# A change to a kernel

A Trainium2 kernel in raw Bass. Each change is traced through the code before it is run; then its result is given, and at the end why.

## The inputs

The reference program's inputs, by name, type and shape:

~~~text
L0_attn_x: float32 [16, 512, 256]
L0_attn_w_qkv: float32 [768, 256]
L0_attn_b_qkv: float32 [768]
L0_attn_w_proj: float32 [256, 256]
L0_attn_b_proj: float32 [256]
L0_attn_pos_independent: float32 [64, 2]
L0_ffn_kernel: bfloat16 [256, 256]
L0_ffn_input_scale: float32 [1]
L0_ffn_kernel_scale: float32 [1]
L0_ffn_bias: bfloat16 [256]
~~~

## The kernel

This version passes the check below. Parts that the changes do not touch are left out, as marked.

~~~python
import itertools
from contextlib import ExitStack
import numpy as np
import concourse.bass as bass
from concourse import mybir
P = 128
B, T, C = 16, 512, 256
H, HD = 16, 16
TT = T // P
CT = C // P
G = 4
HU = H // G
BASE = 2500
EPS = 1e-5
PAIRS = H // 2
ROWS = 4
SLOTS = 12
CHUNKS = 12
ROW = G * SLOTS
WJ = [T - P * j for j in range(TT)]
LAST_SLOT = [3, 7, 11]
QUERY_TILES = [(3,)] * 4 + [(2,)] * 4 + [(1, 0)] * 4
PV_AT = [(1, 0), (2, 3), (3, 3), (0, 0)]
PV_REST_AT = {0: (1, 3), 3: (0, 3)}
MT_AT, FIRST_MT_AT = [(0, 3), (1, 3), (2, 3), (3, 3)], (0, 2)
QK_AT = [(0, 6), (0, 9), (1, 6), (1, 9)]
V_AT = [(2, 6), (2, 9)]
FF_AT = [(2, 0), (2, 0)]
PJ_AT = [(3, 0), (3, 6)]
T_AT = (3, 9)
OUT_AT = 4
FIRST_MT_OUT_AT = (0, 3)
MAX_AT, FIRST_MAX_AT = 2, (0, 1)
QK_HI_AT, QK_LO_AT = [(0, 6), (0, 9), (1, 6), (1, 9)], [(0, 7), (0, 10), (1, 7), (1, 10)]
V_OUT_AT = [(2, 6), (2, 9)]
AH_AT = [(2, 2), (2, 3)]
FF_OUT_AT = [(2, 0), (2, 1)]
RESULT_AT = [(3, 1), (3, 6)]
NORM_AT = [(3, 1), (3, 3), (3, 4), (3, 6)]
XH_AT = [(3, 9), (3, 10)]
XL_AT = [(3, 9), (0, 2)]
INVERT_AT, LAST_INVERT_AT = (0, 8), (2, 11)
LAST_DENOMINATORS_AT, LAST_INVERSES_AT = (3, 7), (3, 9)
STATS_AT, AGGR_AT = [(1, 3), (1, 3), (1, 6), (1, 6)], (1, 7)
MAGIC_AT, FIRST_MAGIC_AT = [(2, 1), (2, 2), (2, 3)], [(0, 1), (0, 3), (0, 4)]
FIRST_CHUNKS = [0, 1, 4, 5, 8, 9, 2, 3, 6, 7, 10, 11]
KINDS = ("PV", "MT", "QK", "V", "FF", "PJ", "T")
ORDER = [(KINDS[kind], i) for _, kind, i in sorted((at, kind, i) for kind, ats in enumerate(
    (PV_AT, MT_AT, QK_AT, V_AT, FF_AT, PJ_AT, [T_AT, T_AT])) for i, at in enumerate(ats))]
assert len(ORDER) % 2 == 0
MISC_BANK = {job: n % 2 for n, job in enumerate(ORDER)}
MASKED = -1.0e30
LEAST = -3.0e38
Q_HI, K_HI = slice(0, 2), slice(0, 3, 2)
Q_LO, K_LO = 2, 1
# ... lines 56 to 62 left out
ALU = mybir.AluOpType
ACT = mybir.ActivationFunctionType
AX_X = mybir.AxisListType.X
AX_XY = mybir.AxisListType.XY
def due(jobs, g, k, lag=0):
    return [i for i, (jg, jk) in enumerate(jobs) if SLOTS * jg + jk == SLOTS * g + k - lag]
def position_tables():
    dim = C // 2
    freqs = (1.0 / BASE ** (np.arange(dim, dtype=np.float64) / dim))[: dim - C // 4].astype(np.float32)
    angle = np.arange(T, dtype=np.float64)[None, :] * freqs.astype(np.float64)[:, None]
    c, s = np.cos(angle).reshape(8, 8, T), np.sin(angle).reshape(8, 8, T)
    q = np.concatenate([c, s], axis=1).reshape(P, T)
    k = np.concatenate([c - s, c + s], axis=1).reshape(P, T)
    return [a.reshape(4, 32, T).swapaxes(0, 1).reshape(P, T).astype(np.float32) for a in (q, k)]
def build(nc, x, w_qkv, b_qkv, w_proj, b_proj, pos, ffn_w, s_in, s_k, ffn_b, feat_q, feat_k, out):
    with ExitStack() as ctx:
        def sb(name, shape, dt):
            return ctx.enter_context(nc.sbuf_tensor(name, shape, dt))
        def ps(name, shape):
            return ctx.enter_context(nc.psum_tensor(name, shape, F32))
        def sem(name):
            return ctx.enter_context(nc.semaphore(name))
        STK = sb("stacks", [P, PAIRS, 2, T], F32R)
        EXT = sb("low_features", [P, PAIRS // 2, 2, T], F32R)
        PROBS = sb("probs", [P, HU * (T + sum(WJ))], F32)
        X = sb("x_ring", [P, 4, TT, C], F32)
        XN = sb("xn", [P, TT, C], F32)
        XH = sb("xnT_hi", [P, CT, T], F32R)
        XL = sb("xnT_lo", [P, CT, T], F32R)
        QKP = sb("qk_parts", [P, 2, ROWS, 2, T], F32R)
        VA = sb("v_ones", [P, TT, H, HD, 2], F32)
        VS = sb("v_rows", [P, TT, C], F32)
        OT = sb("out_T", [P, T], F32)
        AS = sb("attn", [P, 2, CT, T], F32)
        DEN = sb("denominators", [P, T // 8], F32)
        RT = sb("last_inverses_T", [P, 2, TT * HU], F32)
        RTX = sb("last_inverses_T_wide", [P, 2, TT * HU, HD], F32)
        RDEN = sb("denominators_inv", [P, T // 8], F32)
        AH = sb("attn_hi", [P, CT, T], F32R)
        AL = sb("attn_lo", [P, CT, T], F32R)
        XB = sb("xnT_bf16", [P, CT, T], BF16)
        QZ = sb("quant_work", [P, 2, CT, T], F32)
        QT, QM = QZ[:, 0], QZ[:, 1]
        QE = XN[:, :, :].rearrange("p t c -> p (t c)").rearrange("p (a n) -> p a n", n=T)
        XQ = sb("xq", [P, CT, T], BF16)
        Y1 = XB[:, :, :].rearrange("p a n -> p (a n)").rearrange("p (t c) -> p t c", c=C)
        MX = sb("row_max", [P, 2, 72], F32)
        MTS = sb("neg_max_T", [HU * 2 * TT, 2, P], F32R)
        ST6 = sb("bn_six", [P, TT, 6], F32)
        MV = sb("mean_var", [P, TT, 2], F32)
        VE = sb("var_eps", [P, TT], F32)
        RSTD = sb("rstd", [P, TT], F32)
        NH = sb("neg_half", [P, TT], F32)
        NM = sb("neg_mean", [P, TT], F32)
        NMR = sb("neg_mean_rstd", [P, TT], F32)
        WH = sb("w_qkvT_hi", [P, CT, 3 * C], F32R)
        WL = sb("w_qkvT_lo", [P, CT, 3 * C], F32R)
        PH = sb("w_projT_hi", [P, CT, C], F32R)
        PL = sb("w_projT_lo", [P, CT, C], F32R)
        KQ = sb("ffn_w_q", [P, CT, C], BF16)
        IDF = sb("ident_f32", [P, P], F32)
        NID = sb("neg_ident_f32", [P, P], F32)
        CMQ = sb("causal_mask_q", [P, T], BF16)
        BQ = sb("b_qkv", [P, 6], F32)
        BP = sb("b_proj", [P, C], F32)
        BF = sb("b_ffn", [P, C], BF16)
        SC = sb("ffn_scales", [P, 5], F32)
        POS = sb("pos_col", [P, 1], F32)
        HEAD = sb("same_head", [P, P], F32)
        ROWC = sb("rows_of_head", [P, 4], F32)
        CSUM = sb("const_bias", [P, 2], F32)
        CPART = sb("const_bias_parts", [P, 5, 2], F32)
        CLO = sb("const_bias_hi", [P, 2], F32R)
        RB = QE
        slabs = PROBS[:, :].rearrange("p (s n) -> p s n", n=T)
        w_raw = slabs[:, 0:3, :].rearrange("p s n -> p (s n)").rearrange("p (m c) -> p m c", c=C)
        wp_raw = AS[:, 0, 0, :].rearrange("p (b c) -> p b c", c=C)
        fq_raw, fk_raw = AS[:, 1, 0, :], AS[:, 1, 1, :]
        kt, ke, km = slabs[:, 4, :], slabs[:, 5, :], slabs[:, 6, :]
# ... lines 142 to 144 left out
        SB_ = [ps(f"score_{i}", [P, 512]) for i in "abc"]
        STB = [ps(f"scoreT_{i}", [P, 512]) for i in "abc"]
        MBS = [ps("misc_a", [P, 512]), ps("misc_b", [P, 512])]
# ... lines 148 to 150 left out
        bq_scaled = sem("q_bias_scaled")
        bp_ready = sem("v_bias_projected")
        bp_made = sem("biases_added")
        first_pair = sem("first_pair_loaded")
        rows_made = sem("head_rows_made")
# ... lines 156 to 163 left out
        feat_raw = sem("features_loaded_raw")
        setup_T = sem("setup_transposed")
        setup_hi = sem("setup_hi_written")
        setup_lo = sem("setup_lo_written")
# ... lines 168 to 234 left out
        def probs(g, j):
            if j == 0:
                o, w, at = HU * T * (g % 2), T, slice(0, T)
            elif j == 1:
                o, w, at = 2 * HU * T, WJ[1], slice(0, WJ[1])
            else:
                o, w, at = 2 * HU * T + HU * WJ[1], WJ[2] + WJ[3], slice(0, WJ[2]) if j == 2 else slice(WJ[2], WJ[2] + WJ[3])
            return PROBS[:, o:o + HU * w].rearrange("p (h n) -> p h n", h=HU)[:, :, at]
        def by_pairs(a):
            return a.rearrange("p (i j) -> p j i", j=4)
        def pair_rows(u):
            return slice(u % 4, P, 4)
        def head_rows(h):
            return slice(64 * (h % 2) + h // 2, 64 * (h % 2) + 64, 4)
        def qk_part(m, part):
            at = ((Q_HI, Q_LO), (K_HI, K_LO))[m % 2][part]
            return QKP[:, m // 2, at, m % 2, :]
        def misc_of(kind, i):
            return MBS[MISC_BANK[kind, i]]
        def probs_slot(g, k):
            if k < 8:
                return probs(g, k // 4)[:, k % 4, :]
            o = 2 * HU * T + HU * WJ[1] + (WJ[2] + WJ[3]) * (k % 4)
            return PROBS[:, o:o + WJ[2] + WJ[3]]
        def rows_of(h):
            return slice(64 * (h % 2), 64 * (h % 2) + 64), h // 2
        def max_rows(g, h):
            o, u = 64 * (h % 2), (HU * g + h) // 2
            if g < 2:
                return EXT[o + 32:o + 34, u, 0, :].bitcast(F32)
            return STK[o + 11:o + 16:4, u, 0, :].bitcast(F32)
        def send_max(eng, g, heads=range(HU)):
            for h in heads:
                eng.dma_start(max_rows(g, h), MTS[2 * TT * h:2 * TT * h + 2 * TT, g % 2, :].bitcast(F32)) \
                    .then_inc(max_loaded[g], 16)
        def wait_alone(eng, always, *pairs):
            held = [(s, v if isinstance(v, int) else eng.compute_val(v)) for s, v in pairs]
            eng.wait_ge(*always)
            for s, v in held:
                eng.wait_ge(s, v)
        def send_attn(eng, b, g):
            r = 64 * (g % 2)
            eng.dma_start(attn_row(b)[r:r + HU * HD, g // 2, :], OT[0:P:2, :]).then_inc(ot_stored[g % 2], 16)
            eng.dma_start(DEN[32 * g:32 * g + 32, :], OT[1:P:2 * HD, :]).then_inc(den_loaded[g % 2], 16)
        def store_last(eng, t):
            eng.wait_ge(out_ready, 2 * B + t + 1)
            eng.dma_start(out[B - 1:B, P * t:P * t + P, :].rearrange("o p c -> p (o c)"), x_slot(B - 1)[:, t, :]) \
                .then_inc(out_stored, 16)
        recips = nc.dram_tensor("recips", (H, T), F32, kind="Internal").ap()
        def attn_row(b):
            return AS[:, bass.ds(b % 2, 1), :, :].rearrange("p o a n -> p (o a) n")
        def x_slot(b):
            return X[:, bass.ds(b % 4, 1), :, :].rearrange("p o t c -> p (o t) c")
        block = ctx.enter_context(nc.Block())
        @block.sync
        def _(sp):
            def load_x(b):
                sp.dma_start(x_slot(b), x[bass.ds(b, 1), :, :].rearrange("o (t p) c -> p (o t) c", p=P)) \
                    .then_inc(x_loaded, 16)
            def load_stack(b, g):
                for u in (2 * g, 2 * g + 1):
                    sp.dma_start(STK[:, u, :, :].bitcast(F32), QKP[pair_rows(u), u // 4, :, :, :].bitcast(F32)) \
                        .then_inc(stack_loaded[g], 16)
            def load_max(b, g):
                sp.wait_ge(mts_ready, 4 * b + g + 1)
                send_max(sp, g)
            def regroup(b, g, early):
                if g == 0 and not early:
                    wait_alone(sp, (w_loaded, 16), (al_ready, b), (rc_ready, b), (ot_ready, 4 * b + g + 1))
                else:
                    sp.wait_ge(ot_ready, 4 * b + g + 1)
                send_attn(sp, b, g)
            def store_recips(b):
                wait_alone(sp, (w_loaded, 16), (rc_ready, b + 1), (rb_loaded, 32 * (b + 1)))
                sp.dma_start(recips.rearrange("h (e j) -> (h e) j", e=8), RDEN[:, :]).then_inc(rc_stored, 16)
            def spread_recips(b, last):
                if not last:
                    wait_alone(sp, (w_loaded, 16), (rc_stored, 16 * (b + 1)), (t_ready, 2 * (b + 3)))
                else:
                    sp.wait_ge(rc_stored, 16 * (b + 1))
                    sp.wait_ge(qm_done, 2 * B)
                for ct in range(CT):
                    src = recips[8 * ct:8 * ct + 8, :].unsqueeze(1).broadcast_to([8, HD, T])
                    sp.dma_start(RB[:, ct, :], src).then_inc(rb_loaded, 16)
            def first_heads_recips():
                sp.wait_ge(rc_ready, B)
                sp.wait_ge(rb_loaded, 32 * B)
                sp.dma_start(recips[0:8, :].rearrange("h (e j) -> (h e) j", e=8), RDEN[0:64, :]).then_inc(rc_stored, 16)
                sp.wait_ge(rc_stored, 16 * B)
                sp.wait_ge(div_done, B - 1)
                sp.dma_start(RB[:, 0, :], recips[0:8, :].unsqueeze(1).broadcast_to([8, HD, T])).then_inc(rb_loaded, 16)
# ... lines 326 to 335 left out
            sp.dma_start(SC[:, 1:2], s_k.partition_broadcast(P)).then_inc(small_loaded, 16)
            sp.dma_start(BP[:, :], b_proj.partition_broadcast(P)).then_inc(small_loaded, 16)
            sp.dma_start(BF[:, :], ffn_b.partition_broadcast(P)).then_inc(small_loaded, 16)
            sp.dma_start(wp_raw, w_proj.rearrange("(m p) c -> p m c", p=P)).then_inc(small_loaded, 16)
            sp.dma_start(kern_raw, ffn_w.rearrange("(m p) c -> p m c", p=P)).then_inc(small_loaded, 16)
            sp.wait_ge(x_loaded, 16)
            load_x(1)
            def load_low_features(g):
                for h in range(HU * g, HU * g + HU):
                    o = 64 * (h % 2)
                    sp.dma_start(EXT[o:o + 32, h // 2, :, :].bitcast(F32),
                                 ext_raw[head_rows(h), :, :, :].bitcast(F32)).then_inc(feat_loaded[g], 16)
# ... lines 348 to 362 left out
            def store_out(b):
                sp.wait_ge(out_ready, 2 * (b + 1))
                sp.dma_start(out[bass.ds(b - 1, 1), :, :].rearrange("o (t p) c -> p (o t) c", p=P),
                             x_slot(b + 3)).then_inc(out_stored, 16)
# ... lines 367 to 412 left out
            sp.wait_ge(out_stored, 16 * (B + 4))
        @block.tensor
        def _(pe):
            mm = nc.tensor.matmul
            bank_read = [None, None]
            def done(kind, i, b):
                return {"V": (vs_ready, 2 * b + i + 3), "T": (xl_ready, 2 * b + i + 5),
                        "QK": (ql_ready, 4 * b + i + 5), "FF": (y1_ready, 2 * b + i + 1),
                        "PV": (ot_ready, 4 * b + (i + 1) % G), "PJ": (out_ready, 2 * b + i + 1), "MT": (mts_ready, 4 * b + i + 2)}[kind]
            def misc(kind, i, b):
                n = MISC_BANK[kind, i]
                if bank_read[n]:
                    pe.wait_ge(*bank_read[n])
                bank_read[n] = done(kind, i, b)
                return MBS[n]
            def split3(o, a, b_, n):
                (ah, al), (bh, bl) = a, b_
                for ct in range(CT):
                    for i, (l, r) in enumerate(((ah, bh), (ah, bl), (al, bh))):
                        last = mm(o, l(ct), r(ct), start=(ct == 0 and i == 0), stop=(ct == CT - 1 and i == 2))
                return last
            def job_T(b, ct):
                if ct == 0:
                    pe.wait_ge(xn_ready, TT * (b + 1))
                bank = misc("T", ct, b - 2)
                for t in range(TT):
                    last = nc.tensor.transpose(bank[:, P * t:P * t + P], XN[:, t, P * ct:P * ct + P], IDF[:, :])
                last.then_inc(t_ready, 1)
            def job_QK(b, m):
                col = P * [0, 2, 1, 3][m]
                if m == 0:
                    pe.wait_ge(xl_ready, 2 * (b + 1))
                bank = misc("QK", m, b - 1)
                split3(bank[:, :], (lambda ct: WH[:, ct, col:col + P], lambda ct: WL[:, ct, col:col + P]),
                       (lambda ct: XH[:, ct, :], lambda ct: XL[:, ct, :]), T).then_inc(qk_ready, 1)
            def by_tokens(bank, i, ah, al, bh, bl):
                for t in (2 * i, 2 * i + 1):
                    o = bank[:, C * (t % 2):C * (t % 2) + C]
                    last = split3(o, (lambda ct: ah[:, ct, P * t:P * t + P], lambda ct: al[:, ct, P * t:P * t + P]),
                                  (bh, bl), C)
                return last
            def job_V(b, i):
                by_tokens(misc("V", i, b - 1), i, XH, XL, lambda ct: WH[:, ct, 2 * C:3 * C], lambda ct: WL[:, ct, 2 * C:3 * C]) \
                    .then_inc(v_ready, 1)
            def job_PJ(b, i):
                if i == 0:
                    pe.wait_ge(al_ready, b + 2)
                by_tokens(misc("PJ", i, b + 1), i, AH, AL, lambda ct: PH[:, ct, :], lambda ct: PL[:, ct, :]).then_inc(pj_ready, 1)
            def job_FF(b, i):
                if i == 0:
                    pe.wait_ge(xq_ready, b + 1)
                    pe.wait_ge(kq_made, 1)
                bank = misc("FF", i, b)
                for t in (2 * i, 2 * i + 1):
                    for ct in range(CT):
                        last = mm(bank[:, C * (t % 2):C * (t % 2) + C], XQ[:, ct, P * t:P * t + P], KQ[:, ct, :],
                                  start=(ct == 0), stop=(ct == CT - 1))
                last.then_inc(ff_ready, 1)
            def job_MT(b, g):
                pe.wait_ge(mh_done, 4 * b + g + 1)
                bank = misc("MT", (g - 1) % G, b if g else b - 1)
                for part, ident in enumerate((IDF, NID)):
                    last = mm(bank[0:HU * 2 * TT, 0:P], MX[:, g % 2, 32 * part:32 * part + 32], ident[:, :],
                              start=(part == 0), stop=(part == 1))
                last.then_inc(mt_ready, 1)
            def scores(b, g, c, n=None):
                early = n is not None
                n = CHUNKS * g + c if n is None else n
                rows, u = rows_of(HU * g + (c % 4 ^ 1))
                if c == 0 and not early:
                    pe.wait_ge(stack_loaded[g], 32 * (b + 1))
                if n >= 3 or not early:
                    pe.wait_ge(max_done, ROW * b + n - 2)
                o = 0
                for qt in QUERY_TILES[c]:
                    w = P * (qt + 1)
                    last = mm(SB_[n % 3][:, o:o + w], STK[rows, u, 0, P * qt:P * qt + P], STK[rows, u, 1, 0:w],
                              start=True, stop=True)
                    o += w
                    if qt == QUERY_TILES[c][-1]:
                        last.then_inc(s_ready, 1)
                    yield
            def scores_T(b, g, k, first):
# ... lines 496 to 505 left out
                for j in tiles:
                    bank = STB[n % 3][:, o:o + WJ[j]]
                    o += WJ[j]
                    last = mm(bank, STK[rows, u, 1, P * j:P * j + P], STK[rows, u, 0, P * j:T], start=True, stop=(g >= 2))
# ... lines 510 to 516 left out
            def in_turn(*streams):
                streams = list(streams)
                while streams:
                    streams = [x for x in streams if next(x, streams) is not streams]
            def pv(b, g, tiles, then):
                if 0 in tiles:
                    if g == 0:
                        pe.wait_ge(va_ready, b + 1)
                    misc("PV", g, b if g < 3 else b + 1)
                elif then and g < 3:
                    job_MT(*then)
                bank = misc_of("PV", g)
# ... lines 529 to 541 left out
            def warm(n, bank):
                for _ in range(n):
                    mm(bank[:, :], CMQ[:, 0:P], CMQ[:, :], start=True, stop=True)
# ... lines 545 to 547 left out
            for ct in range(CT):
                for m in range(4):
                    last = nc.tensor.transpose(by_pairs(SB_[ct][:, P * m:P * m + P]), w_raw[:, m, P * ct:P * ct + P], IDF[:, :])
                last.then_inc(setup_T, 1)
            warm(7, STB[2])
            banks = [misc("T", ct, -2) for ct in range(CT)]
            for t in range(TT):
                pe.wait_ge(xn_ready, t + 1)
                for ct in range(CT):
                    last = nc.tensor.transpose(banks[ct][:, P * t:P * t + P], XN[:, t, P * ct:P * ct + P], IDF[:, :])
                    if t == TT - 1:
                        last.then_inc(t_ready, 1)
            pe.wait_ge(head_made, 3)
            pe.wait_ge(feat_raw, 48)
            mm(STB[1][:, 0:2], HEAD[:, :], POS[:, 0:1].broadcast_to([P, 2]), start=True, stop=True).then_inc(csum_ready, 1)
            warm(8, STB[2])
            pe.wait_ge(setup_lo, 2)
            for m in range(2):
                pe.wait_ge(xb_ready, m + 1)
                job_QK(0, m)
            pe.wait_ge(wv_loaded, 16)
            for ct in range(CT):
                for m in range(2):
                    last = nc.tensor.transpose(SB_[2][:, C * ct + P * m:C * ct + P * m + P],
                                               w_raw[:, 4 + m, P * ct:P * ct + P], IDF[:, :])
            last.then_inc(setup_T, 1)
            pe.wait_ge(small_loaded, 16 * 7)
            pe.wait_ge(csum_copied, 1)
            for m in (2, 3):
                job_QK(0, m)
            pe.wait_ge(setup_lo, 3)
            def project_bias():
                pe.wait_ge(setup_lo, 4)
                pe.wait_ge(bq_scaled, 1)
                for ct in range(CT):
                    for i, w in enumerate((PH, PL)):
                        last = mm(STB[0][:, 0:C], BQ[:, 4 + ct:5 + ct].broadcast_to([P, P]), w[:, ct, :].bitcast(F32),
                                  start=(ct == 0 and i == 0), stop=(ct == CT - 1 and i == 1))
                last.then_inc(bp_ready, 1)
            def warm_halves(n):
                for _ in range(n):
                    for half, bank in ((slice(0, 64), STB[2]), (slice(64, P), STB[1])):
                        mm(bank[:, :], STK[half, 0, 1, 0:P], STK[half, 0, 0, :], start=True, stop=True)
            job_V(0, 0)
            pe.wait_ge(first_pair, 16)
            for n, c in enumerate(FIRST_CHUNKS):
                if n == CHUNKS // 2:
                    pe.wait_ge(stack_loaded[0], 32)
                in_turn(scores(0, 0, c, n))
                if n == 5:
                    job_V(0, 1)
                else:
                    warm_halves(1)
            for ct in range(CT):
                for m in range(2):
                    last = nc.tensor.transpose(STB[0][:, C * ct + P * m:C * ct + P * m + P], wp_raw[:, m, P * ct:P * ct + P],
                                               IDF[:, :])
            last.then_inc(setup_T, 1)
            warm_halves(2)
            pe.wait_ge(ident_steps, 8)
            job_MT(0, 0)
            for c in range(CHUNKS):
                in_turn(scores(0, 1, c))
                if c == 2:
                    for ct in range(CT):
                        job_T(1, ct)
                elif c == 8:
                    project_bias()
                else:
                    warm_halves(1)
            pe.wait_ge(consts_made, 4)
            pe.wait_ge(bp_made, 1)
            def last_denominators(g):
                pe.wait_ge(ot_ready, 4 * (B - 1) + g + 1)
                for t in range(TT):
                    o = HU * (TT * (g - 2) + t)
                    last = mm(SB_[2][:, o:o + HU], OT[:, P * t:P * t + P], IDF[:, 1:P:2 * HD], start=True, stop=True)
                last.then_inc(lt_ready, 1)
            def last_inverses(g):
                r = 64 * (g % 2)
                pe.wait_ge(lw_ready, g - 1)
                for t in range(TT):
                    last = mm(SB_[0][r:r + 64, P * t:P * t + P], RTX[:, g - 2, HU * t:HU * t + HU, :].rearrange("p h d -> p (h d)"),
                              IDF[:, :], start=True, stop=True)
                last.then_inc(ly_ready, 1)
            def body(b, first, last, more):
                if not first and not last:
                    for n in range(2):
                        job = [x for x in ORDER if MISC_BANK[x] == n][-1]
                        bank_read[n] = done(*job, b - 1)
                for g in range(G):
                    nb, ng = (b, g + 2) if g < 2 else (b + 1, g - 2)
                    ahead = not (last and g >= 2)
                    for k in range(SLOTS):
# ... lines 642 to 659 left out
                        if not last:
                            for i in due(QK_AT, g, k):
                                job_QK(b + 1, i)
                            for i in due(V_AT, g, k):
                                job_V(b + 1, i)
                        for i in due(FF_AT, g, k):
                            job_FF(b, i)
# ... lines 667 to 677 left out
            pv(B - 1, 3, range(TT), None)
            banks = STB + [MBS[1 - MISC_BANK["PV", 3]]]
            everything, first_half, last_half = (slice(0, P), 0), (slice(0, 64), 1), (slice(64, P), 1)
            def last_PJ(part, a, w, start=False, stop=False, signal=None):
                rows, ct = part
                for t in range(TT):
                    last = mm(banks[t][:, 0:C], a[rows, ct, P * t:P * t + P], w[rows, ct, :], start=start, stop=stop)
                    if signal is not None:
                        last.then_inc(signal, 1)
# ... lines 687 to 691 left out
            last_denominators(3)
            mm(SB_[1][64:P, :], IDF[:, 0:P:2], OT[:, :], start=True, stop=True).then_inc(la_ready, 1)
            pe.wait_ge(al_ready, B + 1)
            last_PJ(everything, AL, PH)
# ... lines 696 to 708 left out
        def _(act):
            A = nc.scalar.activation
# ... lines 711 to 714 left out
            for m in range(4):
                act.dma_start(BQ[:, m:m + 1], b_qkv[P * m:P * m + P].rearrange("(j i) -> i j", j=4),
                              allow_slow_non_contiguous=True).then_inc(bq_loaded, 16)
            def V_evac(b, i):
                act.wait_ge(v_ready, 2 * b + i + 1)
                if i == 0 and not (isinstance(b, int) and b == 0):
                    act.wait_ge(va_ready, b)
                A(VS[:, 2 * i:2 * i + 2, :], misc_of("V", i)[:, :].rearrange("p (t c) -> p t c", c=C), ACT.Copy).then_inc(vs_ready, 1)
            def XH_evac(b, ct):
                act.wait_ge(t_ready, 2 * b + ct + 1)
                A(XH[:, ct, :], misc_of("T", ct)[:, :], ACT.Copy).then_inc(xh_ready, 1)
            def XB_evac(b, ct):
                A(XB[:, ct, :], misc_of("T", ct)[:, :], ACT.Copy).then_inc(xb_ready, 1)
            def QK_evac(b, m):
                act.wait_ge(qk_ready, 4 * b + m + 1)
                for g in ((0, 1) if m < 2 else (2, 3)):
                    act.wait_ge(stack_loaded[g], 32 * b)
                bias = [0, 2, 1, 3][m]
                A(qk_part(m, 0), misc_of("QK", m)[:, :].unsqueeze(1).broadcast_to([P, 2, T]), ACT.Identity, bias=BQ[:, bias:bias + 1]).then_inc(qh_ready, 1)
            def max_hi(b, g):
                act.wait_ge(max_done, ROW * b + CHUNKS * (g + 1))
                whole = MX[:, g % 2, 0:32].rearrange("p (h i t) -> p h i t", i=2, t=TT)[:, :, 1, :]
                both = MX[:, g % 2, :].rearrange("p (c n) -> p c n", c=2)[:, :, 0:32] \
                    .rearrange("p c (h i t) -> p c h i t", i=2, t=TT)[:, :, :, 0, :]
                A(both.bitcast(F32R), whole.unsqueeze(1).broadcast_to([P, 2, HU, TT]), ACT.Copy).then_inc(mh_done, 1)
            def max_T(b, g):
                act.wait_ge(mt_ready, 4 * b + g + 1)
                A(MTS[:, g % 2, :], misc_of("MT", (g - 1) % G)[0:HU * 2 * TT, 0:P], ACT.Copy, scale=-1.0).then_inc(mts_ready, 1)
            def normalise(b, t):
                if t == 0:
                    act.wait_ge(t_ready, 2 * b)
                    if not (isinstance(b, int) and b == 1):
                        act.wait_ge(qm_done, 2 * b)
                wait_alone(act, (w_loaded, 16), (nmr_done, b + 1))
                A(XN[:, t, :], x_slot(b)[:, t, :], ACT.Identity, scale=RSTD[:, t:t + 1], bias=NMR[:, t:t + 1]) \
                    .then_inc(xn_ready, 1)
            for ct in range(CT):
                act.wait_ge(setup_T, ct + 1)
                A(WH[:, ct, 0:C], SB_[ct][:, 0:C], ACT.Copy, scale=HD ** -0.5)
                A(WH[:, ct, C:2 * C], SB_[ct][:, C:2 * C], ACT.Copy).then_inc(setup_hi, 1)
            act.wait_ge(bq_loaded, 64)
            A(BQ[:, 0:2], BQ[:, 0:2], ACT.Copy, scale=HD ** -0.5).then_inc(bq_scaled, 1)
            act.wait_ge(nmr_done, 1)
            for t in range(TT):
                A(XN[:, t, :], x_slot(0)[:, t, :], ACT.Identity, scale=RSTD[:, t:t + 1], bias=NMR[:, t:t + 1]) \
                    .then_inc(xn_ready, 1)
            for ct in range(CT):
                XH_evac(0, ct)
            act.wait_ge(csum_ready, 1)
            A(CSUM[:, :], STB[1][:, 0:2], ACT.Copy).then_inc(csum_copied, 1)
            for ct in range(CT):
                act.wait_ge(xl_ready, ct + 1)
                XB_evac(0, ct)
            act.wait_ge(bq_scaled, 1)
            def first_QK_evac(m):
                act.wait_ge(qk_ready, m + 1)
                bias = [0, 2, 1, 3][m]
                A(qk_part(m, 0)[:, 0, :], misc_of("QK", m)[:, :], ACT.Identity, bias=BQ[:, bias:bias + 1]).then_inc(qh_ready, 1)
                act.wait_ge(qh_ready, m + 1)
                A(qk_part(m, 0)[:, 1, :], qk_part(m, 0)[:, 0, :].bitcast(F32), ACT.Copy).then_inc(qc_ready, 1)
            for m in (0, 1):
                first_QK_evac(m)
            act.wait_ge(setup_T, 3)
            A(WH[:, :, 2 * C:3 * C], SB_[2][:, :].rearrange("p (a c) -> p a c", c=C), ACT.Copy).then_inc(setup_hi, 1)
            for m in (2, 3):
                first_QK_evac(m)
            for t in range(TT):
                normalise(1, t)
            for i in range(2):
                V_evac(0, i)
            max_hi(0, 0)
            max_T(0, 0)
            act.wait_ge(mts_ready, 1)
            send_max(act, 0, (2, 3))
            act.wait_ge(setup_T, 4)
            A(PH[:, :, :], STB[0][:, :].rearrange("p (a c) -> p a c", c=C), ACT.Copy).then_inc(setup_hi, 1)
            act.wait_ge(qz_done, 1)
            for ct in range(CT):
                XH_evac(1, ct)
                XB_evac(1, ct)
            act.wait_ge(kq_made, 1)
            def out_T(b, g, skip_wait):
                act.wait_ge(pv_done, 4 * b + g + 1)
                if not skip_wait:
                    before = (g - 1) % 2, 16 * (2 * b + (g + 1) // 2)
                    act.wait_ge(ot_stored[before[0]], before[1])
                    act.wait_ge(den_loaded[before[0]], before[1])
                if g == 3 and isinstance(b, int) and b == B - 1:
                    act.wait_ge(lt_ready, 1)
                A(OT[:, :], misc_of("PV", g)[:, :], ACT.Copy).then_inc(ot_ready, 1)
            def attn_hi(b, ct):
                if ct == 0:
                    act.wait_ge(div_done, b + 1)
                    act.wait_ge(pj_ready, 2 * (b + 1))
                A(AH[:, ct, :], attn_row(b)[:, ct, :], ACT.Copy).then_inc(ah_ready, 1)
            def body(b, first, last, more):
                for g in range(G):
                    for k in range(SLOTS):
                        pb, pg = (b, g - 1) if g else (b - 1, 3)
                        if (g, k) == FIRST_MAX_AT if first and g == 0 else k == MAX_AT:
                            if not (last and g == 3):
                                max_hi(*((b, g + 1) if g < 3 else (b + 1, 0)))
                        if k == OUT_AT and not (first and g == 0):
                            if g == 0:
                                out_T(pb, pg, False)
                            if not (last and g == 3):
                                max_T(*((b, g + 1) if g < 3 else (b + 1, 0)))
                            if g > 0:
# ... lines 823 to 827 left out
                        w = WJ[k // 4] if k < 8 else WJ[2] + WJ[3]
                        A(probs_slot(g, k), STB[(SLOTS * g + k) % 3][:, 0:w], ACT.Exp).then_inc(exp_done, 1)
                        if first and (g, k) == FIRST_MT_OUT_AT:
                            max_T(b, 1)
                        if not last:
                            for i in due(QK_HI_AT, g, k):
                                QK_evac(b + 1, i)
                            for i in due(V_OUT_AT, g, k):
                                V_evac(b + 1, i)
                        if more:
                            for t in due(NORM_AT, g, k):
# ... lines 839 to 859 left out
            def last_hi(n, rows, ct):
                act.wait_ge(div_done, B + n)
                A(AH[rows, ct, :], last_attn[rows, ct, :], ACT.Copy).then_inc(ah_ready, 1)
# ... lines 863 to 872 left out
        def _(dve):
            V = nc.vector
            def stats(b, t):
                if t == 0:
                    dve.wait_ge(x_loaded, 16 * (b + 1))
                V.bn_stats(ST6[:, t, :], x_slot(b)[:, t, :]).then_inc(bn_done, 1)
            def aggregate(b):
                if not (isinstance(b, int) and b == 0):
                    dve.wait_ge(ve_done, b)
                    dve.wait_ge(nm_done, b)
                for t in range(TT):
                    wait_alone(dve, (x_loaded, 16), (bn_done, 4 * b + t + 1))
                    V.bn_aggr(MV[:, t, :], ST6[:, t, :]).then_inc(mv_done, 1)
            def T_lo(b, ct):
                if isinstance(b, int) and b == 0:
                    dve.wait_ge(xh_ready, ct + 1)
                else:
                    dve.wait_ge(xb_ready, 2 * b + ct + 1)
                V.tensor_tensor(XL[:, ct, :], misc_of("T", ct)[:, :], XH[:, ct, :].bitcast(F32), ALU.subtract) \
                    .then_inc(xl_ready, 1)
            def QK_lo(b, m):
                bias = [0, 2, 1, 3][m]
                dve.wait_ge(qh_ready, 4 * b + m + 1)
                V.scalar_tensor_tensor(out=qk_part(m, 1), in0=misc_of("QK", m)[:, :], scalar=BQ[:, bias:bias + 1],
                                       in1=qk_part(m, 0)[:, 0, :].bitcast(F32), op0=ALU.add, op1=ALU.subtract) \
                    .then_inc(ql_ready, 1)
            def chunk_max(b, g, c, n=None):
                n, h, o = CHUNKS * g + c if n is None else n, c % 4 ^ 1, 0
                wait_alone(dve, (x_loaded, 16), (s_ready, ROW * b + n + 1))
                for qt in QUERY_TILES[c]:
                    w = P * (qt + 1)
                    bank = SB_[n % 3][:, o:o + w]
                    o += w
                    last = V.tensor_tensor_reduce(bank, bank, CMQ[:, T - w:T], 1.0, LEAST, ALU.add, ALU.max,
                                                  MX[:, g % 2, 8 * h + 4 + qt:8 * h + 5 + qt])
                last.then_inc(max_done, 1)
            def invert(b):
                for i in range(2):
                    dve.wait_ge(den_loaded[i], 32 * (b + 1))
                V.reciprocal(RDEN[:, :], DEN[:, :]).then_inc(rc_ready, 1)
            def result(b, i):
                dve.wait_ge(pj_ready, 2 * b + i + 3)
                dve.wait_ge(xy_ready, b + 1)
                xs = x_slot(b + 4)[:, 2 * i:2 * i + 2, :]
                V.tensor_tensor(xs, misc_of("PJ", i)[:, :].rearrange("p (t c) -> p t c", c=C), xs, ALU.add) \
                    .then_inc(out_ready, 1)
            def quant_magic(b, part):
# ... lines 920 to 933 left out
            def then(ins):
                step[0] += 1
                ins.then_inc(setup_step, 1)
                dve.wait_ge(setup_step, step[0])
            dve.sem_inc(out_ready, 2)
            dve.wait_ge(ident_steps, 3)
            V.tensor_reduce(ROWC[:, :], IDF[:, :].rearrange("p (a d j) -> p d a j", d=HD, j=4)[:, 0:4, :, :], AX_XY, ALU.add) \
                .then_inc(rows_made, 1)
            for t in range(TT):
# ... lines 943 to 959 left out
            for ct in range(CT):
                T_lo(0, ct)
            dve.wait_ge(small_loaded, 16 * 7)
            then(V.reciprocal(SC[:, 4:5], SC[:, 1:2]))
            then(V.reciprocal(SC[:, 2:3], SC[:, 0:1]))
            then(V.tensor_tensor(SC[:, 3:4], SC[:, 0:1], SC[:, 1:2], ALU.mult))
            stats(1, 0)
            QK_lo(0, 0)
            stats(1, 1)
            QK_lo(0, 1)
            stats(1, 2)
            dve.wait_ge(setup_hi, 3)
            V.tensor_tensor(WL[:, :, 2 * C:3 * C], SB_[2][:, :].rearrange("p (a c) -> p a c", c=C),
                            WH[:, :, 2 * C:3 * C].bitcast(F32), ALU.subtract).then_inc(setup_lo, 1)
            stats(1, 3)
            QK_lo(0, 2)
            aggregate(1)
            QK_lo(0, 3)
            dve.wait_ge(ident_steps, 5)
            dve.wait_ge(consts_made, 1)
            for n, c in enumerate(FIRST_CHUNKS):
                chunk_max(0, 0, c, n)
            dve.wait_ge(kq_step, 3)
            V.tensor_scalar(ke.bitcast(I32), kt.bitcast(I32), 0x7F800000, None, ALU.bitwise_and).then_inc(kq_step, 1)
            dve.wait_ge(kq_step, 4)
            V.scalar_tensor_tensor(out=km, in0=ke, scalar=E4_LEAST, in1=km, op0=ALU.max, op1=ALU.mult) \
                .then_inc(kq_step, 1)
            for c in range(CHUNKS):
                chunk_max(0, 1, c)
                if c == 4:
                    dve.wait_ge(setup_hi, 4)
                    V.tensor_tensor(PL[:, :, :], STB[0][:, :].rearrange("p (a c) -> p a c", c=C), PH[:, :, :].bitcast(F32),
                                    ALU.subtract).then_inc(setup_lo, 1)
                if c in (6, 8):
                    T_lo(1, c // 2 - 3)
            dve.wait_ge(bp_ready, 1)
            V.tensor_tensor(BP[:, :], STB[0][:, 0:C], BP[:, :], ALU.add).then_inc(bp_made, 1)
            def invert_last(g):
                dve.wait_ge(lt_ready, g - 1)
                o = HU * TT * (g - 2)
                V.reciprocal(RT[:, g - 2, :], SB_[2][:, o:o + HU * TT]).then_inc(li_ready, 1)
                dve.wait_ge(li_ready, g - 1)
                V.tensor_copy(RTX[:, g - 2, :, :], RT[:, g - 2, :].unsqueeze(2).broadcast_to([P, TT * HU, HD])).then_inc(lw_ready, 1)
            def body(b, first, last, more):
                for g in range(G):
                    nb, ng = (b, g + 2) if g < 2 else (b + 1, g - 2)
                    ahead = not (last and g >= 2)
                    for k in range(SLOTS):
                        if ahead:
                            chunk_max(nb, ng, k)
                        if not last:
                            for i in due(XL_AT, g, k):
                                if not (first and g == 0) and (g < 3 or more):
                                    T_lo(b + 1 if g < 3 else b + 2, i)
                            for i in due(QK_LO_AT, g, k):
                                QK_lo(b + 1, i)
                        if not first:
                            for i in due(RESULT_AT, g, k):
                                result(b - 1, i)
                        if (g, k) == INVERT_AT and not first:
                            invert(b - 1)
                        if last and (g, k) == LAST_INVERT_AT:
                            for i in range(2):
                                dve.wait_ge(den_loaded[i], 32 * B - 16)
# ... lines 1024 to 1043 left out
            def last_lo(n, rows, ct):
                dve.wait_ge(ah_ready, 2 * B - 1 + n)
                V.tensor_tensor(AL[rows, ct, :], at[rows, ct, :], AH[rows, ct, :].bitcast(F32), ALU.subtract).then_inc(al_ready, 1)
# ... lines 1047 to 1061 left out
            for t in range(TT):
                dve.wait_ge(pj_ready, 2 * B + t + 1)
                xs = x_slot(B - 1)[:, t, :]
                V.tensor_tensor(xs, (STB + [MBS[1 - MISC_BANK["PV", 3]]])[t][:, 0:C], xs, ALU.add).then_inc(out_ready, 1)
        @block.gpsimd
        def _(pool):
            GP = nc.gpsimd
            def rstd(b):
                if isinstance(b, int) and b == 0:
                    pool.wait_ge(mv_done, 4)
                else:
                    wait_alone(pool, (ident_steps, 3), (mv_done, 4 * b + 4), (nmr_done, b))
                GP.tensor_scalar(VE[:, :], MV[:, :, 1], 1.0, EPS, ALU.mult, ALU.add).then_inc(ve_done, 1)
                pool.wait_ge(ve_done, b + 1)
                GP.tensor_tensor(RSTD[:, :], VE[:, :], NH[:, :], ALU.pow).then_inc(rstd_done, 1)
                GP.tensor_scalar(NM[:, :], MV[:, :, 0], -1.0, 0.0, ALU.mult, ALU.add).then_inc(nm_done, 1)
                pool.wait_ge(nm_done, b + 1)
                pool.wait_ge(rstd_done, b + 1)
                GP.tensor_tensor(NMR[:, :], NM[:, :], RSTD[:, :], ALU.mult).then_inc(nmr_done, 1)
            def quant_scale(b):
                if isinstance(b, int) and b == 0:
                    pool.wait_ge(xb_ready, 2)
                else:
                    wait_alone(pool, (ident_steps, 3), (xb_ready, 2 * (b + 1)), (xq_ready, b))
                GP.tensor_scalar(QT, XB[:, :, :], SC[:, 2:3], 1.0, ALU.mult, ALU.mult).then_inc(qt_done, 1)
                GP.tensor_scalar(QM, XB[:, :, :], SC[:, 2:3], E4_OVER, ALU.mult, ALU.mult).then_inc(qz_done, 1)
                wait_alone(pool, (ident_steps, 3), (qz_done, b + 1))
                GP.tensor_scalar(QM, QM, 0.0, E4_MAGIC, ALU.mult, ALU.add).then_inc(qk_magic, 1)
            def quant_round(b):
                pool.wait_ge(qm_done, 2 * (b + 1))
                GP.tensor_tensor(QT, QT, QM, ALU.add).then_inc(qr_done, 1)
            def quant_write(b):
                pool.wait_ge(qr_done, b + 1)
                pool.wait_ge(ff_ready, 2 * b)
                GP.tensor_tensor(XQ[:, :, :], QT, QM, ALU.subtract).then_inc(xq_ready, 1)
            def mask(b, g, i):
                wait_alone(pool, (ident_steps, 3), (exp_done, ROW * b + SLOTS * g + LAST_SLOT[i] + 1))
                for j in ((0,), (1,), (2, 3))[i]:
                    d = probs(g, j)[:, :, 0:P]
                    last = GP.affine_select(out=d, in_=d, compare_op=ALU.is_ge, fill=0.0, base=0,
                                            pattern=[[0, HU], [1, P]], channel_multiplier=-1)
                last.then_inc(mask_done, 1)
            def ffn_bias(b):
                pool.wait_ge(y1_ready, 2 * (b + 1))
                GP.tensor_tensor(Y1[:, :, :], Y1[:, :, :], BF[:, :].unsqueeze(1).broadcast_to([P, TT, C]),
                                 ALU.add).then_inc(y2_ready, 1)
            def add_ffn(b):
                pool.wait_ge(y2_ready, b + 1)
                pool.wait_ge(xp_ready, b + 1)
                xs = x_slot(b + 4)
                GP.tensor_tensor(xs, xs, Y1[:, :, :], ALU.add).then_inc(xy_ready, 1)
            def add_bias(b):
                pool.wait_ge(xn_ready, TT * (b + 1))
                pool.wait_ge(bp_made, 1)
                xs = x_slot(b)
                GP.tensor_tensor(xs, xs, BP[:, :].unsqueeze(1).broadcast_to([P, TT, C]), ALU.add) \
                    .then_inc(xp_ready, 1)
            def v_beside_ones(b):
                if isinstance(b, int) and b == 0:
                    pool.wait_ge(vs_ready, 2)
                else:
                    wait_alone(pool, (ident_steps, 3), (vs_ready, 2 * (b + 1)), (pv_done, 4 * b))
                GP.tensor_scalar(VA[:, :, :, :, 0].rearrange("p t h d -> p (t h d)"), VS[:, :, :].rearrange("p t c -> p (t c)"),
                                 1.0, 0.0, ALU.mult, ALU.add).then_inc(va_ready, 1)
            def divide(b):
                at = attn_row(b)
                wait_alone(pool, (ident_steps, 3), (rb_loaded, 32 * (b + 2)), (ot_stored[0], 32 * (b + 1)),
                           (ot_stored[1], 32 * (b + 1)))
                GP.tensor_tensor(at, at, RB, ALU.mult).then_inc(div_done, 1)
            def attn_parts(b):
                at = attn_row(b)
                wait_alone(pool, (ident_steps, 3), (ah_ready, 2 * (b + 1)))
                GP.tensor_tensor(AL[:, :, :], at, AH[:, :, :].bitcast(F32), ALU.subtract) \
                    .then_inc(al_ready, 1)
            def const_rows():
                def row(d, n):
                    return ROWC[:, d:d + 1].broadcast_to([P, n])
                q, k = QKP[:, 1, ROWS - 1, 0, :], QKP[:, 1, ROWS - 1, 1, :]
                pool.wait_ge(rows_made, 1)
                GP.tensor_tensor(q, row(0, T), row(1, T), ALU.add).then_inc(const_made, 1)
                GP.tensor_tensor(CPART[:, 0, :], row(2, 2), row(3, 2), ALU.add).then_inc(cpart_step, 1)
                pool.wait_ge(csum_copied, 1)
                GP.tensor_tensor(CPART[:, 1, :], CSUM[:, :], row(0, 2), ALU.mult).then_inc(cpart_step, 1)
# ... lines 1145 to 1147 left out
                GP.tensor_tensor(CPART[:, 3, :], CPART[:, 2, :], CLO[:, :].bitcast(F32), ALU.subtract).then_inc(cpart_step, 1)
                GP.tensor_tensor(CPART[:, 4, :], CPART[:, 1, :], CPART[:, 0, :], ALU.add).then_inc(cpart_step, 1)
                pool.wait_ge(cpart_step, 6)
                GP.tensor_tensor(k, CPART[:, 3, 0:1].broadcast_to([P, T]), CPART[:, 4, 0:1].broadcast_to([P, T]), ALU.add) \
                    .then_inc(const_made, 1)
            pool.sem_inc(al_ready, 1)
            GP.memset(IDF[:, :], 0.0).then_inc(ident_steps, 1)
            pool.wait_ge(ident_steps, 1)
            GP.affine_select(out=IDF[:, :], in_=IDF[:, :], compare_op=ALU.not_equal, fill=1.0, base=0,
                             pattern=[[-1, P]], channel_multiplier=1).then_inc(ident_steps, 2)
            GP.memset(CMQ[:, :], 0.0).then_inc(ident_steps, 1)
# ... lines 1159 to 1185 left out
            pool.wait_ge(kq_step, 2)
            GP.tensor_scalar(km, km, 0.0, E4_MAGIC, ALU.mult, ALU.add).then_inc(kq_step, 1)
            pool.wait_ge(kq_step, 5)
            GP.tensor_tensor(kt, kt, km, ALU.add).then_inc(kq_step, 1)
            pool.wait_ge(kq_step, 6)
            GP.tensor_tensor(KQ[:, :, :].rearrange("p a c -> p (a c)"), kt, km, ALU.subtract).then_inc(kq_made, 1)
# ... lines 1192 to 1224 left out
_INS = ["L0_attn_x", "L0_attn_w_qkv", "L0_attn_b_qkv", "L0_attn_w_proj", "L0_attn_b_proj",
        "L0_attn_pos_independent", "L0_ffn_kernel", "L0_ffn_input_scale", "L0_ffn_kernel_scale", "L0_ffn_bias"]
def kernel(**inputs):
# ... lines 1228 to 1233 left out
    def give(name, a):
        arrays[name] = a
        args.append(nc.dram_tensor(name, a.shape, _mybir.dt.from_np(a.dtype), kind="ExternalInput").ap())
# ... lines 1237 to 1240 left out
    args.append(nc.dram_tensor("out", (B, T, C), F32, kind="ExternalOutput").ap())
# ... lines 1242 to 1245 left out
~~~

## The check

Each version is built for the chip and then run in the instruction-level simulator with its race detector on. The run must end, and the outputs must be finite and agree with the reference within bounds. A version can fail by a data race, a semaphore race, a deadlock, NaN or inf, wrong values, a read of memory that it has not written, or a refusal by the build. The simulator fills memory that was never written with NaN and refuses most reads of bytes that still belong to an earlier tile.

## Change 1, to the kernel above

~~~diff
--- before.py
+++ after.py
@@ -588,16 +588,12 @@
                 for _ in range(n):
                     for half, bank in ((slice(0, 64), STB[2]), (slice(64, P), STB[1])):
                         mm(bank[:, :], STK[half, 0, 1, 0:P], STK[half, 0, 0, :], start=True, stop=True)
-            job_V(0, 0)
             pe.wait_ge(first_pair, 16)
             for n, c in enumerate(FIRST_CHUNKS):
                 if n == CHUNKS // 2:
                     pe.wait_ge(stack_loaded[0], 32)
                 in_turn(scores(0, 0, c, n))
-                if n == 5:
-                    job_V(0, 1)
-                else:
-                    warm_halves(1)
+                warm_halves(1)
             for ct in range(CT):
                 for m in range(2):
                     last = nc.tensor.transpose(STB[0][:, C * ct + P * m:C * ct + P * m + P], wp_raw[:, m, P * ct:P * ct + P],
@@ -608,10 +604,12 @@
             job_MT(0, 0)
             for c in range(CHUNKS):
                 in_turn(scores(0, 1, c))
-                if c == 2:
+                if c in (1, 3):
+                    job_V(0, c // 2)
+                elif c == 5:
                     for ct in range(CT):
                         job_T(1, ct)
-                elif c == 8:
+                elif c == 7:
                     project_bias()
                 else:
                     warm_halves(1)
@@ -780,14 +778,14 @@
                 first_QK_evac(m)
             for t in range(TT):
                 normalise(1, t)
-            for i in range(2):
-                V_evac(0, i)
             max_hi(0, 0)
             max_T(0, 0)
             act.wait_ge(mts_ready, 1)
             send_max(act, 0, (2, 3))
             act.wait_ge(setup_T, 4)
             A(PH[:, :, :], STB[0][:, :].rearrange("p (a c) -> p a c", c=C), ACT.Copy).then_inc(setup_hi, 1)
+            for i in range(2):
+                V_evac(0, i)
             act.wait_ge(qz_done, 1)
             for ct in range(CT):
                 XH_evac(1, ct)
@@ -990,10 +988,11 @@
                     dve.wait_ge(setup_hi, 4)
                     V.tensor_tensor(PL[:, :, :], STB[0][:, :].rearrange("p (a c) -> p a c", c=C), PH[:, :, :].bitcast(F32),
                                     ALU.subtract).then_inc(setup_lo, 1)
-                if c in (6, 8):
-                    T_lo(1, c // 2 - 3)
-            dve.wait_ge(bp_ready, 1)
-            V.tensor_tensor(BP[:, :], STB[0][:, 0:C], BP[:, :], ALU.add).then_inc(bp_made, 1)
+                if c in (8, 10):
+                    T_lo(1, c // 2 - 4)
+                if c == 9:
+                    dve.wait_ge(bp_ready, 1)
+                    V.tensor_tensor(BP[:, :], STB[0][:, 0:C], BP[:, :], ALU.add).then_inc(bp_made, 1)
             def invert_last(g):
                 dve.wait_ge(lt_ready, g - 1)
                 o = HU * TT * (g - 2)
~~~

### Trace

1. The diff, hunk by hunk.
 - PE first chunk loop: `job_V(0, 0)` before `first_pair` and `job_V(0, 1)` at n == 5 are gone; `warm_halves(1)` runs for all 12 chunks. Touches the misc banks, STB[1], STB[2], `v_ready`.
 - PE second loop: V(0,0) at c = 1, V(0,1) at c = 3, T(1,0) and T(1,1) at c = 5, `project_bias` at c = 7 (STB[0]).
 - ACT: `V_evac(0, 0..1)` moves from before `max_hi(0, 0)` to after the PH copy. Touches VS, `vs_ready`.
 - DVE: `T_lo(1, 0)` and `T_lo(1, 1)` move from c = 6, 8 to c = 8, 10; the BP addition moves from after the loop to c = 9.

2. Bank map. Sorting ORDER gives PV3, MT0, QK0, QK1, PV0, MT1, QK2, QK3, FF0, FF1, PV1, MT2, V0, V1, PJ0, PV2, MT3, PJ1, T0, T1. By parity, bank 0 holds QK0, QK2, V0, MT3, T0 and bank 1 holds MT0, QK1, QK3, V1, T1. The list has 20 entries, so the even assertion holds. `job_MT(0, 0)` calls `misc("MT", 3, -1)`, which is bank 0.

3. Is bank 0 overwritten before it is read, now that MT(0,0) precedes V(0,0)? `misc` follows trace order. T(0,0) leaves (xl_ready, 1). QK0 waits on it and leaves (ql_ready, -4+0+5 = 1). QK2 leaves (ql_ready, 3). MT(0,0) now waits ql_ready >= 3 and leaves (mts_ready, -4+3+2 = 1). V(0,0) waits mts_ready >= 1 and leaves (vs_ready, -2+0+3 = 1). T(1,0) waits vs_ready >= 1 and leaves (xl_ready, 3). The ACT read of QK2 is covered too: `QK_lo` waits `qh_ready` for that evacuation before `ql_ready` rises. Bank 0 is ordered.

4. Bank 1: QK3 leaves (ql_ready, 4); V(0,1) waits on it and leaves (vs_ready, 2); T(1,1) waits vs_ready >= 2 and leaves (xl_ready, 4). Both entries handed to `body` are xl_ready 3 and 4, the values the old order also left, so the first MT and QK jobs of the body wait for the right thing.

5. Do the operands of the later V jobs survive? They read XH, XL and WH/WL columns 2C to 3C. `pe.wait_ge(setup_lo, 3)` still stands before the first loop, so the weights are written. XH is next written by `XH_evac(1, 0)`, which waits `t_ready >= 3`. That increment comes from T(1,0) at c = 5, issued after V at c = 1 and 3. The Trainium skill's TensorE page says matmuls start and complete in program order, so both V jobs have finished reading. XL is written by `T_lo(1, 0)` after `xb_ready >= 3`, which follows the same `t_ready`. No overlap.

6. ACT order by hand: normalise(1, 0..3), `max_hi(0, 0)` (max_done >= 12), `max_T(0, 0)` (mt_ready >= 1), mts_ready >= 1, `send_max`, setup_T >= 4, PH, then V_evac on v_ready 1 and 2. Could PE and ACT close a cycle? PE reaches `job_MT(0, 0)` after the STB[0] transposes without needing any `vs_ready`; it needs mh_done 1 and ident_steps 8. It then runs scores(0,1,0) and scores(0,1,1) on max_done >= 10 and 11, and V(0,0) on mts_ready 1, which ACT gives before it waits for `v_ready`. V(0,1) follows scores c = 3 with max_done >= 13. No edge returns to ACT work that lies after V_evac.

7. Does DVE deliver max_done 13? After the first 12 chunks it waits kq_step 3 and 4, then runs chunk 12. Step 3 is the pool's `GP.tensor_scalar(km, ...)`. This is a new dependency for `vs_ready`: formerly V(0,1) needed only max_done 3. If the pool waited for `vs_ready` 2 in `v_beside_ones(0)` before that increment, there would be a cycle. The call site of `v_beside_ones(0)` is in left-out pool lines, so this cannot be settled. After the kq_step waits it would close: kq_step 5 needs only DVE past chunk 11. The printed text shows no such call up to `kq_made` outside the omitted stretch.

8. DVE second loop. At c = 4 it waits setup_hi 4, the PH copy. ACT issues PH before V_evac, so the moved evacuation does not stand in front of it. PH needs setup_T 4, already behind PE before this loop. `setup_lo` then reaches 4.

9. `project_bias` at c = 7: PE's scores there have n = 19 and wait max_done >= 17, meaning chunk c = 4 of DVE is done. It waits `setup_lo` 4, produced directly after that chunk. DVE needs nothing from PE beyond scores c = 4 there. STB[0] was read by PH (ACT) and PL (DVE), and setup_lo 4 implies both, since PL waited setup_hi 4. The overwrite is safe.

10. DVE c = 8: `T_lo(1, 0)` waits xb_ready 3. Chain: T(1,0) at PE c = 5, V_evac for both banks, `qz_done` 1, XH_evac, XB_evac. PE gets to c = 5 with max_done >= 15, long past. `qz_done` comes from the pool's `quant_scale(0)`, as before; the wait on the DVE side is now two chunks later, hence looser. At c = 9 `bp_ready` needs only PE c = 7. At c = 10 `T_lo(1, 1)` needs xb_ready 4, from the same ACT run. PE's later scores c = 8 to 11 need max_done 18 to 21; max_done 21 is chunk c = 8, whose increment precedes its T_lo. No cycle.

11. Is STB[0] touched while DVE adds BP at c = 9? PE between c = 8 and 11 writes SB_ banks and, through `warm_halves`, STB[1] and STB[2] only. The first `scores_T` comes after `pe.wait_ge(bp_made, 1)`, which remains. Could pool code waiting on `bp_made` be hurt? It rises earlier than before, behind a complete write of BP, so `add_bias` reads the finished sum.

12. The extra `warm_halves` at n = 5 reads STK pair 0 after `first_pair` and writes STB[1]/STB[2]. STB[1] was read for CSUM, and `pe.wait_ge(csum_copied, 1)` stands earlier. At c = 2 in the second loop it is the same access. Neither bank carries live data before the body.

13. VS written later: its first reader is `v_beside_ones(0)` on vs_ready 2, and the values are unchanged. The next V evacuation, for b = 1, waits `va_ready` 1. `max_hi` moving ahead depends only on max_done 12; MTS and the `send_max` source wait on mts_ready 1.

14. Weighing: every bank handover, STB[0] reuse and XH/XL overwrite has a printed wait. The one residue is a deadlock through the omitted pool order of step 7, possible but unshown. The riskiest new access is V(0,0) overwriting bank 0 after the MT(0,0) result; it is closed by `pe.wait_ge(*bank_read[n])` with (mts_ready, 1). The forecast is a pass.

Verdict before the run: it passes the check (chance of passing: 87 in 100).

### Result

The version passed the check. It also gave the right result on a Trainium2 chip.

## Why change 1 passed

A near version deadlocked:

~~~text
DeadlockException: Deadlock detected!
simulate(): machine quiescent with 18 timeline(s) still parked — deadlock:
  Core 0: PE waits for ACT, ACT waits for PE.
  The program has branches, so an instruction said to be still to come may never run.
  Core 0: PE is stuck at I-588 (Matmult, kernel.py:475): v_rows_written (Sem179) is 0 and must be >= 1. ACT I-2758 (Activation, kernel.py:721) would add 1, but comes 3 instructions after I-2753, where ACT is stuck; 7 more instructions would add to it.
[cut]
~~~

From that version to this one:

~~~diff
--- before.py
+++ after.py
@@ -595,20 +595,19 @@
                 in_turn(scores(0, 0, c, n))
                 warm_halves(1)
-            job_V(0, 0)
+            for ct in range(CT):
+                for m in range(2):
+                    last = nc.tensor.transpose(STB[0][:, C * ct + P * m:C * ct + P * m + P], wp_raw[:, m, P * ct:P * ct + P],
+                                               IDF[:, :])
+            last.then_inc(setup_T, 1)
+            warm_halves(2)
             pe.wait_ge(ident_steps, 8)
             job_MT(0, 0)
             for c in range(CHUNKS):
                 in_turn(scores(0, 1, c))
-                if c == 1:
-                    for ct in range(CT):
-                        for m in range(2):
-                            last = nc.tensor.transpose(STB[0][:, C * ct + P * m:C * ct + P * m + P],
-                                                       wp_raw[:, m, P * ct:P * ct + P], IDF[:, :])
-                    last.then_inc(setup_T, 1)
-                elif c == 2:
+                if c in (1, 3):
+                    job_V(0, c // 2)
+                elif c == 5:
                     for ct in range(CT):
                         job_T(1, ct)
-                elif c == 5:
-                    job_V(0, 1)
                 elif c == 7:
                     project_bias()
@@ -784,12 +783,12 @@
             act.wait_ge(mts_ready, 1)
             send_max(act, 0, (2, 3))
-            V_evac(0, 0)
             act.wait_ge(setup_T, 4)
             A(PH[:, :, :], STB[0][:, :].rearrange("p (a c) -> p a c", c=C), ACT.Copy).then_inc(setup_hi, 1)
+            for i in range(2):
+                V_evac(0, i)
             act.wait_ge(qz_done, 1)
             for ct in range(CT):
                 XH_evac(1, ct)
                 XB_evac(1, ct)
-            V_evac(0, 1)
             act.wait_ge(kq_made, 1)
             def out_T(b, g, skip_wait):
@@ -990,6 +989,6 @@
                     V.tensor_tensor(PL[:, :, :], STB[0][:, :].rearrange("p (a c) -> p a c", c=C), PH[:, :, :].bitcast(F32),
                                     ALU.subtract).then_inc(setup_lo, 1)
-                if c in (6, 7):
-                    T_lo(1, c - 6)
+                if c in (8, 10):
+                    T_lo(1, c // 2 - 4)
                 if c == 9:
                     dve.wait_ge(bp_ready, 1)
~~~

The easiest place to break was misc bank 0, which the setup uses in the order MT(0,0), V(0,0), T(1,0). ACT runs `max_T(0, 0)` before `V_evac(0, 0)`, so PE must issue `job_MT(0, 0)` before `job_V(0, 0)`. It does. `misc` waits on the reader of the last job traced on that bank: MT(0,0) waits ql_ready >= 3, left by QK2. V(0,0) waits mts_ready >= 1, which `max_T(0, 0)` gives before ACT comes to wait for `v_ready`.

The near version put `job_V(0, 0)` ahead of `job_MT(0, 0)`. `bank_read[n] = done(kind, i, b)` then made MT(0,0) wait vs_ready >= 1. That is the message's `v_rows_written` at 0, with PE stuck at I-588. The increment comes from ACT I-2758, likely `V_evac(0, 0)`, three instructions after I-2753. The message as cut does not say what I-2753 waits for; likely it is the `max_T(0, 0)` activation waiting for mt_ready >= 1, which only the blocked MT(0,0) gives. Both versions place the evacuation after `max_T(0, 0)`, so PE's order decides.

The rule is in the code: jobs sharing a bank must be issued by PE in an order that ACT's in-order evacuations can serve.

The trace in hindsight. The forecast was right. Steps 3 and 6 decided it: step 3 recounts correctly to ql_ready 3, mts_ready 1, vs_ready 1 and xl_ready 3 on bank 0, and step 6 finds that PE reaches `job_MT(0, 0)` without any `vs_ready`. Step 6 leaves out the ql_ready >= 3 wait, but step 3 has it. Step 12 leaves out the new warm-up at c == 8, which writes the same two banks as at c == 2. Step 7 left a deadlock open because the call of `v_beside_ones(0)` is not printed; the simulator's pass settles that no such cycle exists there. Step 11 places the first `scores_T` after the `bp_made` wait, though the calls in `body` are left out.

To carry over. When jobs that share a PSUM bank through a wait on the last job's reader are reordered on PE, recompute each job's bank and inherited wait, then check that the engine evacuating them reaches those evacuations in the same order.
